# A change to a kernel

A Trainium2 kernel in raw Bass. Each change is traced through the code before it is run; then its result is given, and at the end why.

## The inputs

From the reference program:

~~~python
kernel_name = 'mk_vit_tower_d2_tok_img1024_r4_8de3d7'
~~~

The reference program's inputs, by name, type and shape:

~~~text
x: float32 [128, 3, 128, 128]
L0_tok_pixel_masks: float32 [4, 1, 168, 168]
L0_tok_conv_w: float32 [256, 3, 14, 14]
L0_tok_class_emb: float32 [256]
L0_tok_la_ln_q_g: float32 [256]
L0_tok_la_ln_q_b: float32 [256]
L0_tok_la_wq: float32 [256, 256]
L0_tok_la_ln_kv_g: float32 [256]
L0_tok_la_ln_kv_b: float32 [256]
L0_tok_la_wkv: float32 [256, 512]
L0_tok_la_proj_w: float32 [256, 256]
L0_tok_la_proj_b: float32 [256]
L0_tok_ga_ln_q_g: float32 [256]
L0_tok_ga_ln_q_b: float32 [256]
L0_tok_ga_wq: float32 [256, 256]
L0_tok_ga_ln_kv_g: float32 [256]
L0_tok_ga_ln_kv_b: float32 [256]
L0_tok_ga_wkv: float32 [256, 512]
L0_tok_ga_proj_w: float32 [256, 256]
L0_tok_ga_proj_b: float32 [256]
L0_tok_mod_w: float32 [256, 256]
L0_tok_mod_b: float32 [256]
L0_attn_Wq: float32 [256, 256]
L0_attn_bq: float32 [256]
L0_attn_Wk: float32 [256, 256]
L0_attn_bk: float32 [256]
L0_attn_Wv: float32 [256, 256]
L0_attn_bv: float32 [256]
L0_attn_Wo: float32 [256, 256]
L0_ffn_router_w: float32 [256, 8]
L0_ffn_w1: float32 [8, 256, 1024]
L0_ffn_b1: float32 [8, 1024]
L0_ffn_w2: float32 [8, 1024, 256]
L0_ffn_b2: float32 [8, 256]
L0_ffn_gamma: float32 [8, 256]
L0_ffn_beta: float32 [8, 256]
L1_attn_Wqkv: float32 [768, 256]
L1_attn_Wout: float32 [256, 256]
L1_ffn_base_W: float32 [256, 256]
L1_ffn_base_b: float32 [256]
L1_ffn_shared_A: float32 [16, 256]
L1_ffn_shared_B: float32 [256, 16]
L1_ffn_routed_A: float32 [6, 16, 256]
L1_ffn_routed_B: float32 [6, 256, 16]
L1_ffn_router_W: float32 [6, 256]
L1_ffn_router_b: float32 [6]
~~~

## The kernel

This version passes the check below. Parts that the changes do not touch are left out, as marked.

~~~python
from contextlib import ExitStack
import concourse.bass as bass
from concourse import mybir
ALU = mybir.AluOpType
ACT = mybir.ActivationFunctionType
AX = mybir.AxisListType.X
F32 = mybir.dt.float32
F32R = mybir.dt.float32r
U32 = mybir.dt.uint32
P = 128
C = 256
CH = C // P
NW = 9
NP = 9
KC = 5
KREST = 588 - 4 * P
GRP = 3
H8, DH8 = 8, 32
H16, D16 = 16, 16
T = NW + 1
QKV = 3 * C
E, FF = 8, 1024
FC = FF // P
BT = 2
NB = T // BT
BW = BT * P
PIECES = 8
# ... lines 28 to 32 left out
LAQ, LAKV, GAQ, GAKV = 0, 4, 8, 12
# ... lines 34 to 36 left out
def vision_tower(nc, d, out):
    ctx = ExitStack()
    with ctx:
        def sb(name, shape, dt=F32, scope=None):
            return (scope or ctx).enter_context(nc.sbuf_tensor(name, shape, dt))
        sems = {}
        def sem(name):
            if name not in sems:
                sems[name] = ctx.enter_context(nc.semaphore(name))
            return sems[name]
        pair = [ctx.enter_context(nc.psum_tensor(f"banks{2 * i}", [P, 2, 512], F32)) for i in range(4)]
        def bank(i, a=0, b=C):
            return pair[i // 2][:, i % 2, a:b]
        h = sb("h", [P, T * C])
# ... lines 51 to 63 stand in the diff
        wc_raw = sb("wc_raw", [P, KC, C], F32, tok)
        wc_hi = sb("wc_hi", [P, KC, C], F32R, tok)
# ... lines 66 to 73 left out
        xn = sb("xn", [P, NP * C], F32, tok)
        xg_hi = sb("xg_hi", [P, 2, C], F32R, tok)
        xg_lo = sb("xg_lo", [P, 2, C], F32R, tok)
        kv_sb = sb("kv_sb", [P, NP + 1, 2 * C], F32, tok)
        prod = sb("prod", [P, (NP + 1) * C], F32, tok)
        vprod = sb("vprod", [P, (NP + 1) * C], F32, tok)
        red = sb("red", [P, C], F32, tok)
        redn = sb("redn", [P, C], F32, tok)
# ... lines 82 to 87 stand in the diff
        den = sb("den", [P, H8], F32, tok)
        rden = sb("rden", [P, H8], F32, tok)
# ... lines 90 to 92 left out
        local = sb("local", [P, NW * C], F32, tok)
        w_q = sb("w_q", [P, CH, C], F32, tok)
        w_proj = sb("w_proj", [P, CH, C], F32, tok)
        w_mod = sb("w_mod", [P, CH, C], F32, tok)
        w_gq = sb("w_gq", [P, CH, C], F32, tok)
        w_gkv = sb("w_gkv", [P, CH, 2 * C], F32, tok)
        w_gproj = sb("w_gproj", [P, CH, C], F32, tok)
# ... lines 100 to 118 stand in the diff
        a_den = sb("a_den", [P, T * H16], F32, att)
        a_rden = sb("a_rden", [P, T * H16], F32, att)
        a_o = sb("a_o", [P, T * C], F32, att)
        a_oT = sb("a_oT", [P, 2, C], F32, att)
        att.close()
# ... lines 124 to 138 left out
        beta = sb("beta", [E, C], F32, moe)
        w_rt = sb("w_rt", [P, CH, E], F32, moe)
# ... lines 141 to 187 left out
        def phase(eng, n):
            eng.drain().then_inc(sem("phase_ended"), 1)
            eng.wait_ge(sem("phase_ended"), 5 * n)
# ... lines 191 to 194 left out
        def mm_rows(pe, dst, aT, w, a, b):
            for c in range(CH):
                last = pe.matmul(dst, aT[:, c * P:(c + 1) * P], w[:, c, a:b], start=(c == 0), stop=(c == CH - 1))
            return last
        def turn(pe, dst, src):
            for c in range(CH):
                last = pe.transpose(dst[:, c * P:(c + 1) * P], src[:, c * P:(c + 1) * P], ident[:, :])
            return last
        class Chain:
            def __init__(self, eng, name):
                self.eng, self.sem, self.n = eng, sem(name), 0
            def __call__(self, ins):
# ... lines 207 to 237 stand in the diff
            for c in range(CH):
                act.activation(dst[:, c * P:(c + 1) * P], src[:, c * P:(c + 1) * P], ACT.Identity,
                               scale=vecs[:, v + c:v + c + 1], bias=vecs[:, v + 2 + c:v + 3 + c]).then_inc(sem(name), 1)
        def load_x(sp, n, g):
            if n > 0:
                sp.wait_ge(sem("x_lo_made"), NP * (n - 1) + GRP * g + GRP)
# ... lines 244 to 254 left out
        def split_x_lo(pool, n, k):
            pool.wait_ge(sem("x_hi_made"), NP * n + k + 1)
            pool.tensor_tensor(x_lo[:, k, :], xraw[:, k].rearrange("p c b -> p (c b)"), x_hi[:, k, :],
                               ALU.subtract).then_inc(sem("x_lo_made"), 1)
# ... lines 259 to 264 stand in the diff
                last = mm3(pe, bank(k % 2), a, (wc_hi[:, c, :], wc_lo[:, c, :]), c == 0, c == KC - 1)
            last.then_inc(sem("conv_done"), 1)
        def copy_pe(act, n, k):
            if n > 0:
                act.wait_ge(sem("xn_made"), NP * (n - 1) + k + 1)
                act.wait_ge(sem("summed"), (NP - 1) * n)
            act.wait_ge(sem("conv_done"), NP * n + k + 1)
            act.activation(pe_sb[:, k * C:(k + 1) * C], bank(k % 2), ACT.Copy).then_inc(sem("pe_copied"), 1)
        def measure(dve, n, k):
            dve.wait_ge(sem("pe_copied"), NP * n + k + 1)
# ... lines 275 to 295 left out
            dve.tensor_scalar(veps[0][:, :], mv[0][:, :, 1], 1e-5, None, ALU.add).then_inc(sem("var_made"), 1)
        def normalize_patch(act, n, k):
            act.wait_ge(sem("nmr_made"), n + 1)
            if n > 0:
                act.wait_ge(sem("xT_done"), NP * (n - 1) + k + 1)
            normalize(act, xn[:, k * C:(k + 1) * C], pe_sb[:, k * C:(k + 1) * C], k).then_inc(sem("xn_made"), 1)
        def turn_patch(pe, n, k):
            pe.wait_ge(sem("xn_made"), NP * n + k + 1)
# ... lines 304 to 308 left out
                act.wait_ge(sem("kv_done"), NP * n + k + 1 - earlier(k, NP))
# ... lines 310 to 315 left out
        def project_kv(pe, n, k):
            pe.wait_ge(sem("xg_lo_made"), NP * n + k + 1)
            if n > 0 or k >= 2:
                pe.wait_ge(sem("kv_copied"), NP * n + k + 1 - earlier(k, NP))
            dst = bank(4 + k % 2, 0, 512)
            for c in range(CH):
                a = [x[:, k % 2, c * P:(c + 1) * P] for x in (xg_hi, xg_lo)]
                last = mm3(pe, dst, a, (wkv_hi[:, c, :], wkv_lo[:, c, :]), c == 0, c == CH - 1)
            last.then_inc(sem("kv_done"), 1)
        def copy_kv(act, n, k):
            if n > 0:
                act.wait_ge(sem("vprod_made"), n)
            act.wait_ge(sem("kv_done"), NP * n + k + 1)
            act.activation(kv_sb[:, k, :], bank(4 + k % 2, 0, 512), ACT.Copy).then_inc(sem("kv_copied"), 1)
        def normalize_red(act, n):
            act.wait_ge(sem("nmr_made"), n + 1)
# ... lines 332 to 339 left out
                act.wait_ge(sem("q_done"), n)
# ... lines 341 to 344 left out
            mm_rows(pe, bank(7), redT, w_q, 0, C).then_inc(sem("q_done"), 1)
        def copy_q(act, n):
            act.wait_ge(sem("q_done"), n + 1)
            if n > 0:
                act.wait_ge(sem("score_made"), n)
            act.activation(q_sb[:, :], bank(7), ACT.Copy, scale=C ** -0.5).then_inc(sem("q_made"), 1)
# ... lines 351 to 354 left out
        def over_keys(x):
            return x.unsqueeze(1).broadcast_to([P, NP, H8])
        def slots_of(n):
            return NP + 1 if n < NW else NP
        def score(dve, n):
# ... lines 360 to 367 stand in the diff
            dve.wait_ge(sem("score_link"), 4 * n + 2)
            links = 2
            if n < NW:
                dve.tensor_tensor(by_key(sc), by_key(sc), over_keys(sc[:, NP * H8:]), ALU.add)\
                   .then_inc(sem("score_link"), 1)
                dve.wait_ge(sem("score_link"), 4 * n + 3)
                links = 3
            dve.tensor_reduce(smax[:, :], by_head(sc), AX, ALU.max).then_inc(sem("score_link"), 1)
            dve.wait_ge(sem("score_link"), 4 * n + links + 1)
            dve.tensor_tensor(by_key(sc), by_key(sc), over_keys(smax[:, :]), ALU.subtract).then_inc(sem("score_made"), 1)
        def weigh(dve, n):
            dve.wait_ge(sem("exp_made"), n + 1)
            dve.tensor_reduce(den[:, :], by_head(pr), AX, ALU.add).then_inc(sem("weigh_link"), 1)
            dve.wait_ge(sem("weigh_link"), 2 * n + 1)
            dve.reciprocal(rden[:, :], den[:, :]).then_inc(sem("weigh_link"), 1)
            dve.wait_ge(sem("weigh_link"), 2 * n + 2)
            dve.tensor_tensor(by_key(attn), by_key(pr), over_keys(rden[:, :]), ALU.mult).then_inc(sem("attn_made"), 1)
# ... lines 385 to 392 stand in the diff
            ns = slots_of(n)
            dve.wait_ge(sem("vprod_made"), n + 1)
            if n > 0:
                dve.wait_ge(sem("aggT_done"), n)
            dve.tensor_reduce(agg[:, :], vprod[:, 0:ns * C].rearrange("p (k c) -> p c k", k=ns), AX, ALU.add)\
               .then_inc(sem("agg_made"), 1)
        def exponent(act, n):
            act.wait_ge(sem("score_made"), n + 1)
            act.activation(pr[:, :], sc[:, 0:NP * H8], ACT.Exp).then_inc(sem("exp_made"), 1)
        def turn_agg(pe, n):
            pe.wait_ge(sem("agg_made"), n + 1)
            if n < NW - 1:
                pe.wait_ge(sem("redT_made"), CH * (n + 2))
            else:
                pe.wait_ge(sem("aggT_copied"), n)
            turn(pe, bank(6), agg).then_inc(sem("aggT_done"), 1)
        def copy_aggT(act, n):
            act.wait_ge(sem("aggT_done"), n + 1)
            if n > 0:
                act.wait_ge(sem("proj_done"), n)
            act.activation(aggT[:, :], bank(6), ACT.Copy).then_inc(sem("aggT_copied"), 1)
        def project_agg(pe, n):
            pe.wait_ge(sem("aggT_copied"), n + 1)
            if n < NW - 1:
                pe.wait_ge(sem("q_made"), n + 2)
            else:
                pe.wait_ge(sem("local_made"), n)
            mm_rows(pe, bank(7), aggT, w_proj, 0, C).then_inc(sem("proj_done"), 1)
        def add_local(dve, n):
            dve.wait_ge(sem("residual_made"), n + 1)
# ... lines 423 to 428 stand in the diff
                    conv(pe, n + 1, k)
            for k in range(NP):
# ... lines 431 to 437 left out
                if not first and k == 5:
# ... lines 439 to 444 stand in the diff
            normalize_red(act, n)
            for k in range(NP):
                normalize_patch(act, n, k)
                if not last:
# ... lines 449 to 478 left out
                pool.wait_ge(sem("xn_made"), NP * (n + 1))
# ... lines 480 to 484 left out
        def round_dve(dve, n, first, last):
# ... lines 486 to 492 left out
            for k in range(NP):
# ... lines 494 to 496 left out
                if not last and k == 5:
                    shift_of(dve, n + 1)
                if not first and k == 2:
# ... lines 500 to 600 stand in the diff
        def seen(layer, name, count):
            return count + layer * ENDS.get(name, T)
# ... lines 603 to 627 left out
        def value_slot(t):
            if t in VALUES_ON_POOL:
                return a_prod[:, 2 + VALUES_ON_POOL.index(t) % 2, :]
            return a_prod[:, VALUES_ON_DVE.index(t) % 2, :]
        def wait_value_slot(eng, layer, t):
            mine = VALUES_ON_POOL if t in VALUES_ON_POOL else VALUES_ON_DVE
            i = mine.index(t)
# ... lines 635 to 641 stand in the diff
                pool.wait_ge(sem("a_qkv_made"), seen(layer, "qkv_made", 2 * t + 1))
                if i >= 2:
                    pool.wait_ge(sem("a_pool_prod_used"), before + i - 1)
                score_products(pool, kind, t, n, a_prod[:, 2 + i % 2, :]).then_inc(sem("a_pool_prod_made"), 1)
            for t in VALUES_ON_POOL:
                if t in (VALUES_ON_POOL[0], VALUES_ON_POOL[2]):
# ... lines 648 to 671 stand in the diff
                if t in SUMS_ON_DVE:
                    pe.wait_ge(sem("a_o_made"), len(SUMS_ON_DVE) * layer + SUMS_ON_DVE.index(t) + 1)
                    turn(pe, bank(t % 2), a_o[:, t * C:(t + 1) * C]).then_inc(sem("a_o_turned"), 1)
# ... lines 675 to 677 left out
                else:
                    summed = [q for q in VALUES_ON_DVE if q not in SUMS_ON_DVE]
                    pe.wait_ge(sem("a_dve_values_made"), len(summed) * layer + summed.index(t) + 1)
                ns = keys(layer, t)
                for c in range(CH):
                    for k in range(ns):
# ... lines 684 to 698 stand in the diff
                    pe.wait_ge(sem("a_h_made"), seen(layer, "h_made", t - 1))
                mm_rows(pe, bank(6 + t % 2), a_oT[:, t % 2, :], wo, 0, C).then_inc(sem("a_o_done"), 1)
            for t in range(T):
                turn_o(t)
# ... lines 703 to 730 stand in the diff
                act.activation(a_p[:, part], a_s[:, part], ACT.Exp, scale=D16 ** -0.5).then_inc(sem("a_exp_made"), 1)
            for t in range(T):
                act.wait_ge(sem("a_o_turned"), seen(layer, "o_turned", t + 1))
                if t >= 2:
# ... lines 735 to 751 stand in the diff
            late = []
# ... lines 753 to 761 left out
                    dve.wait_ge(sem("a_qkv_made"), seen(layer, "qkv_made", 2 * t + 1))
# ... lines 763 to 817 left out
            tile_stats(dve, "experts" if layer == 0 else "low rank", t, h_at(t))
# ... lines 819 to 842 left out
            pe.wait_ge(sem("moe_small_loaded"), 32)
# ... lines 844 to 871 left out
                    pe.wait_ge(sem("w_lo_made"), PIECES * (2 * ep + par + 1))
# ... lines 873 to 901 left out
        def load_expert(sp, e):
            rows_of = slice(e * P, (e + 1) * P)
            sp.dma_start(w1raw[e % 2][:, :], d["w1"][rows_of, :]).then_inc(sem(f"w_loaded{e % 2}"), 16)
            sp.dma_start(w2raw[e % 2][:, :], d["w2"][rows_of, :]).then_inc(sem(f"w_loaded{e % 2}"), 16)
        def load_vectors(sp, e):
            par = e % 2
            sp.dma_start(b1[par][:, :], d["b1"][:, e * FC:(e + 1) * FC]).then_inc(sem(f"v_loaded{par}"), 16)
            for dst, name in ((b2, "b2"), (gam, "gamma")):
                sp.dma_start(dst[par][:, :], d[name][:, e * C:(e + 1) * C].broadcast_to([P, C]))\
                  .then_inc(sem(f"v_loaded{par}"), 16)
# ... lines 912 to 929 left out
            pool.tensor_tensor(lo, raw, hi, ALU.subtract).then_inc(sem("w_lo_made"), 1)
        def act_experts(act):
            act.sem_inc(sem("gelu_made"), START["gelu_made"])
            normalized_scales(act, "experts")
            def norm(t):
                normalize(act, x2[:, t * C:(t + 1) * C], h_at(t), t, 1).then_inc(sem("x2_made"), 1)
# ... lines 936 to 949 left out
            def experts(ep, end):
# ... lines 951 to 962 left out
                        split_w_hi(act, ep + par, 1 - par, piece(j))
# ... lines 964 to 970 stand in the diff
            pool.wait_ge(sem("x2_made"), T)
            def block_input(ep, blk):
                par, b = divmod(blk, NB)
# ... lines 974 to 994 left out
                pool.tensor_tensor(h_at(BT * b, BT), h_at(BT * b, BT), gm[:, :], ALU.add).then_inc(sem("y_added"), 1)
                pool.wait_ge(sem("y_added"), n + 1)
            def experts(ep, end):
# ... lines 998 to 1080 left out
                dve.wait_ge(sem("y_added"), NB * (E - 1) + b + 1)
# ... lines 1082 to 1131 left out
            def norm(t):
                if t >= 2:
                    act.wait_ge(sem("z_turned"), t - 1)
                normalize(act, z_xn[:, t % 2, :], h_at(t), t, 1).then_inc(sem("z_xn_made"), 1)
# ... lines 1136 to 1184 left out
        def _(sp):
# ... lines 1186 to 1190 left out
            two = lambda name: d[name].rearrange("(c p) n -> p c n", p=P)
            sp.dma_start(wkv_raw[:, :, :], two("la_wkv")).then_inc(sem("wkv_loaded"), 16)
            sp.dma_start(vecs[:, :], d["vecs"]).then_inc(sem("wkv_loaded"), 16)
            sp.dma_start(rows[:, :], d["rows"].broadcast_to([P, len(ROWS) * C])).then_inc(sem("wkv_loaded"), 16)
            for dst, name in ((w_q, "la_wq"), (w_proj, "la_proj_w"), (w_mod, "mod_w"), (w_gq, "ga_wq"),
                              (w_gkv, "ga_wkv"), (w_gproj, "ga_proj_w")):
                sp.dma_start(dst[:, :, :], two(name)).then_inc(sem("tok_w_loaded"), 16)
# ... lines 1198 to 1222 stand in the diff
            sp.dma_start(z_base[:, :, :], two("base_w")).then_inc(sem("z_loaded"), 16)
            sp.dma_start(z_rows[:, :], d["z_rows"].broadcast_to([P, C + E6])).then_inc(sem("z_loaded"), 16)
# ... lines 1225 to 1229 left out
        def _(pool):
# ... lines 1231 to 1245 left out
            for n in range(1, NW - 2):
# ... lines 1247 to 1255 stand in the diff
            pool_experts(pool)
# ... lines 1257 to 1263 stand in the diff
            pe.wait_ge(sem("wc_made"), 2)
# ... lines 1265 to 1271 left out
            round_pe(pe, 0, True, False)
# ... lines 1273 to 1281 stand in the diff
            pe_experts(pe)
            phase(pe, 3)
            pe_attention(pe, 1)
            phase(pe, 4)
            pe_lora(pe)
        @block.scalar
        def _(act):
# ... lines 1289 to 1299 left out
            for c in range(CH):
                act.activation(wkv_hi[:, c, :], wkv_raw[:, c, :], ACT.Copy).then_inc(sem("wkv_hi_made"), 1)
            round_act(act, 0, True, False, False)
            for n in range(1, NW - 2):
# ... lines 1304 to 1312 stand in the diff
            act_experts(act)
            phase(act, 3)
            act_attention(act, 1)
            phase(act, 4)
            act_lora(act)
        @block.vector
        def _(dve):
# ... lines 1320 to 1338 left out
            for c in range(CH):
                dve.tensor_scalar(wkv_raw[:, c, :], wkv_raw[:, c, :], vecs[:, LAKV + c:LAKV + c + 1], None, ALU.mult)\
                   .then_inc(sem("wkv_scaled"), 1)
            shift_of(dve, 0)
            dve.wait_ge(sem("wkv_hi_made"), CH)
# ... lines 1344 to 1358 stand in the diff
            dve_experts(dve)
            phase(dve, 3)
            dve_attention(dve, 1)
            phase(dve, 4)
# ... lines 1363 to 1369 left out
    tok = lambda name: a["L0_tok_" + name]
# ... lines 1371 to 1405 left out
~~~

## The check

Each version is built for the chip and then run in the instruction-level simulator with its race detector on. The run must end, and the outputs must be finite and agree with the reference within bounds. A version can fail by a data race, a semaphore race, a deadlock, NaN or inf, wrong values, a read of memory that it has not written, or a refusal by the build. The simulator fills memory that was never written with NaN and refuses most reads of bytes that still belong to an earlier tile. The race detector takes semaphore waits and drains, with what follows from them, as order. Queue order serves between TensorE's matmuls and transposes, except in the row-tile case below; on another engine it does not order a compute instruction's write after an earlier compute instruction's read, whatever the distance. It also counts as data races, when nothing orders them, two engines on one PSUM bank and 32-partition quadrant, reads included; two matmuls from different row tiles of one tiling mode into one bank and quadrant; and two Pool instructions in which different Q7 cores both read or both write the same 16 partitions, the cores being counted from each operand's start partition. A wait on an engine's compute instruction covers its earlier compute instructions. Most reads of SBUF or PSUM bytes last written under another tensor's name are refused, padding included.

## Change 1, to the kernel above

~~~diff
--- before.py
+++ after.py
@@ -51,13 +51,13 @@
         ident = sb("ident", [P, P])
         iota = sb("iota", [P, 8])
         pick = sb("pick", [64, P], F32R)
-        stats = [sb(f"stats{i}", [P, T, 6]) for i in range(2)]
-        mv = [sb(f"mv{i}", [P, T, 2]) for i in range(2)]
-        veps = [sb(f"veps{i}", [P, T]) for i in range(2)]
+        stats = [sb(f"stats{i}", [P, T, 6]) for i in range(3)]
+        mv = [sb(f"mv{i}", [P, T, 2]) for i in range(3)]
+        veps = [sb(f"veps{i}", [P, T]) for i in range(3)]
         mhalf = sb("mhalf", [P, 10])
         spare = sb("spare", [P, 2])
-        rstd = [sb(f"rstd{i}", [P, T]) for i in range(2)]
-        nmr = [sb(f"nmr{i}", [P, T]) for i in range(2)]
+        rstd = [sb(f"rstd{i}", [P, T]) for i in range(3)]
+        nmr = [sb(f"nmr{i}", [P, T]) for i in range(3)]
         def h_at(t, n=1):
             return h[:, t * C:(t + n) * C]
         tok = ExitStack()
@@ -82,6 +82,7 @@
         red_sum = sb("red_sum", [P, C], F32, tok)
         redT = sb("redT", [P, C], F32, tok)
         q_sb = sb("q_sb", [P, C], F32, tok)
+        g_q = red_sum
         sc = sb("sc", [P, (NP + 1) * H8], F32, tok)
         smax = sb("smax", [P, H8], F32, tok)
         pr = sb("pr", [P, NP * H8], F32, tok)
@@ -100,19 +101,21 @@
         vecs = sb("vecs", [P, 2 * len(VECS)], F32, tok)
         rows = sb("rows", [P, len(ROWS) * C], F32, tok)
         localT = sb("localT", [P, 2, C], F32, tok)
-        gnT = sb("gnT", [P, 2, C], F32, tok)
+        gnT = wc_raw[:, 0:2, :]
         tok.close()
         w1raw = [sb(f"w1raw{i}", [P, CH * FF]) for i in range(2)]
         w2raw = [sb(f"w2raw{i}", [P, FC * C]) for i in range(2)]
+        a_w = [sb(f"a_w{i}", [P, CH, QKV]) for i in range(2)]
+        a_wo = [sb(f"a_wo{i}", [P, CH, C]) for i in range(2)]
         att = ExitStack()
-        a_w = [sb(f"a_w{i}", [P, CH, QKV], F32, att) for i in range(2)]
-        a_wo = [sb(f"a_wo{i}", [P, CH, C], F32, att) for i in range(2)]
         a_bias = sb("a_bias", [64, QKV], F32, att)
         bias_r = sb("bias_r", [64, QKV], F32R, att)
         a_xn = sb("a_xn", [P, 2, C], F32, att)
         a_xT = sb("a_xT", [P, 2, C], F32, att)
         a_qkv = sb("a_qkv", [P, T, QKV], F32, att)
         a_prod = sb("a_prod", [P, 4, T * C], F32, att)
+        g_kv = a_prod[:, 0:2, :].rearrange("p a b -> p (a b)")[:, 0:NW * 2 * C]\
+            .rearrange("p (n c) -> p n c", n=NW)
         a_s = sb("a_s", [P, T * T * H16], F32, att)
         a_p = sb("a_p", [P, T * T * H16], F32, att)
         a_max = sb("a_max", [P, T * H16], F32, att)
@@ -207,31 +210,35 @@
                 ins.then_inc(self.sem, 1)
                 self.n += 1
                 self.eng.wait_ge(self.sem, self.n)
-        LN = ["class", "attention 0", "experts", "attention 1", "low rank"]
-        def ln_place(which):
-            return NW + LN.index(which), 1 - LN.index(which) % 2
-        def inverse_std(pool, n, i=0):
+        SET = {"class": 1, "attention 0": 2, "experts": 1, "attention 1": 0, "low rank": 1}
+        BEFORE = {"class": 0, "attention 0": 0, "experts": 1, "attention 1": NW, "low rank": 2}
+        BATCHES = [("class", 0, NW), ("attention 0", 0, NW - 1), ("class", NW, T), ("attention 0", NW - 1, T),
+                   ("experts", 0, T), ("attention 1", 0, T), ("low rank", 0, T)]
+        def batch_of(which, part):
+            n = [i for i, b in enumerate(BATCHES) if b[0] == which][part]
+            return (NW + n,) + BATCHES[n][1:] + (SET[which],)
+        def inverse_std(pool, n, a=0, b=T, i=0):
             pool.wait_ge(sem("var_made"), n + 1)
-            pool.tensor_tensor(rstd[i][:, :], veps[i][:, :], mhalf[:, :], ALU.pow).then_inc(sem("rstd_made"), 1)
-        def shift_of(dve, n, i=0):
+            pool.tensor_tensor(rstd[i][:, a:b], veps[i][:, a:b], mhalf[:, a:b], ALU.pow).then_inc(sem("rstd_made"), 1)
+        def shift_of(dve, n, a=0, b=T, i=0):
             dve.wait_ge(sem("rstd_made"), n + 1)
-            dve.scalar_tensor_tensor(out=nmr[i][:, :], in0=mv[i][:, :, 0], scalar=-1.0, in1=rstd[i][:, :],
+            dve.scalar_tensor_tensor(out=nmr[i][:, a:b], in0=mv[i][:, a:b, 0], scalar=-1.0, in1=rstd[i][:, a:b],
                                      op0=ALU.mult, op1=ALU.mult).then_inc(sem("nmr_made"), 1)
         def tile_stats(dve, which, t, src):
-            n, i = ln_place(which)
+            i = SET[which]
             dve.bn_stats(stats[i][:, t, :], src).then_inc(sem(f"stats_made{i}"), 1)
-            dve.wait_ge(sem(f"stats_made{i}"), T * stats_before(which) + t + 1)
+            dve.wait_ge(sem(f"stats_made{i}"), T * BEFORE[which] + t + 1)
             dve.tensor_copy(spare[:, 0:1], spare[:, 1:2]).then_inc(sem("spacer"), 1)
             dve.bn_aggr(mv[i][:, t, :], stats[i][:, t, :]).then_inc(sem(f"aggr_made{i}"), 1)
-        def stats_before(which):
-            return (0, NW, 1, NW + 1, 2)[LN.index(which)]
-        def end_stats(dve, which):
-            n, i = ln_place(which)
-            dve.wait_ge(sem(f"aggr_made{i}"), T * (stats_before(which) + 1))
-            dve.tensor_scalar(veps[i][:, :], mv[i][:, :, 1], 1e-5, None, ALU.add).then_inc(sem("var_made"), 1)
-            shift_of(dve, n, i)
-        def normalized_scales(act, which):
-            act.wait_ge(sem("nmr_made"), NW + LN.index(which) + 1)
+        def add_eps(dve, which, part):
+            n, a, b, i = batch_of(which, part)
+            dve.wait_ge(sem(f"aggr_made{i}"), T * BEFORE[which] + b)
+            dve.tensor_scalar(veps[i][:, a:b], mv[i][:, a:b, 1], 1e-5, None, ALU.add).then_inc(sem("var_made"), 1)
+        def end_stats(dve, which, part=0):
+            add_eps(dve, which, part)
+            shift_of(dve, *batch_of(which, part))
+        def normalized_scales(act, which, part=0):
+            act.wait_ge(sem("nmr_made"), batch_of(which, part)[0] + 1)
         def normalize(act, dst, src, t, i=0):
             return act.activation(dst, src, ACT.Identity, scale=rstd[i][:, t:t + 1], bias=nmr[i][:, t:t + 1])
         def affine(act, dst, src, v, name):
@@ -259,6 +266,8 @@
         def conv(pe, n, k):
             if n > 0 or k >= 2:
                 pe.wait_ge(sem("pe_copied"), NP * n + k + 1 - earlier(k, NP))
+            if k < 2 and n >= 4:
+                pe.wait_ge(sem("localT_made" if k == 0 else "patch_made"), n - 3)
             pe.wait_ge(sem("x_lo_made"), NP * n + k + 1)
             for c in range(KC):
                 a = [x[:, k, c * P:(c + 1) * P] for x in (x_hi, x_lo)]
@@ -360,8 +369,9 @@
             ns = slots_of(n)
             dve.wait_ge(sem("kv_copied"), NP * (n + 1))
             dve.wait_ge(sem("q_made"), n + 1)
-            dve.tensor_tensor(prod[:, 0:ns * C].rearrange("p (k c) -> p k c", k=ns), kv_sb[:, 0:ns, 0:C],
-                              q_sb[:, :].unsqueeze(1).broadcast_to([P, ns, C]), ALU.mult).then_inc(sem("score_link"), 1)
+            q, kv = (q_sb, kv_sb) if n < NW else (g_q, g_kv)
+            dve.tensor_tensor(prod[:, 0:ns * C].rearrange("p (k c) -> p k c", k=ns), kv[:, 0:ns, 0:C],
+                              q[:, :].unsqueeze(1).broadcast_to([P, ns, C]), ALU.mult).then_inc(sem("score_link"), 1)
             dve.wait_ge(sem("score_link"), 4 * n + 1)
             dve.tensor_reduce(sc[:, 0:ns * H8], prod[:, 0:ns * C].rearrange("p (x d) -> p x d", d=DH8), AX, ALU.add)\
                .then_inc(sem("score_link"), 1)
@@ -385,8 +395,9 @@
         def value_prod(pool, n):
             ns = slots_of(n)
             pool.wait_ge(sem("attn_made"), n + 1)
+            kv = kv_sb if n < NW else g_kv
             pool.tensor_tensor(vprod[:, 0:ns * C].rearrange("p (k h d) -> p k h d", k=ns, d=DH8),
-                               kv_sb[:, 0:ns, C:2 * C].rearrange("p k (h d) -> p k h d", d=DH8),
+                               kv[:, 0:ns, C:2 * C].rearrange("p k (h d) -> p k h d", d=DH8),
                                by_key(attn, ns).unsqueeze(3).broadcast_to([P, ns, H8, DH8]), ALU.mult)\
                 .then_inc(sem("vprod_made"), 1)
         def aggregate(dve, n):
@@ -423,6 +434,26 @@
             dve.wait_ge(sem("proj_done"), n + 1)
             dve.tensor_tensor(local[:, bass.ds(n * C, C)], bank(7), local[:, bass.ds(n * C, C)], ALU.add)\
                .then_inc(sem("local_made"), 1)
+        def turn_local(pe, n, b=0):
+            pe.wait_ge(sem("local_made"), n + 1)
+            if b == 0:
+                pe.wait_ge(sem("pe_copied"), NP * min(n + 4, NW))
+            else:
+                pe.wait_ge(sem("aggT_copied"), n + 1)
+            turn(pe, bank(b), local[:, n * C:(n + 1) * C]).then_inc(sem("local_turned"), 1)
+        def copy_localT(dve, n, b=0):
+            dve.wait_ge(sem("local_turned"), n + 1)
+            if n >= 2:
+                dve.wait_ge(sem("mod_done"), n - 1)
+            dve.tensor_copy(localT[:, n % 2, :], bank(b)).then_inc(sem("localT_made"), 1)
+        def project_mod(pe, n, b=1):
+            pe.wait_ge(sem("localT_made"), n + 1)
+            mm_rows(pe, bank(b), localT[:, n % 2, :], w_mod, 0, C).then_inc(sem("mod_done"), 1)
+        def token_out(dve, n, b=1):
+            dve.wait_ge(sem("mod_done"), n + 1)
+            dve.tensor_tensor(h_at(n), bank(b), rows[:, C:2 * C], ALU.add).then_inc(sem("patch_made"), 1)
+            dve.wait_ge(sem("patch_made"), n + 1)
+            tile_stats(dve, "attention 0", n, h_at(n))
         def round_pe(pe, n, first, last):
             if not last:
                 for k in range(NP):
@@ -439,6 +470,10 @@
                     turn_agg(pe, n - 1)
                 if not first and k == 7:
                     project_agg(pe, n - 1)
+                if n >= 2 and k == 2:
+                    turn_local(pe, n - 2)
+                if n >= 2 and k == 6:
+                    project_mod(pe, n - 2)
             project_kv(pe, n, NP - 1)
         EARLY = 5
         def round_act(act, n, first, last, second_last):
@@ -500,101 +535,158 @@
                     aggregate(dve, n - 1)
                 if not first and k == 7:
                     add_local(dve, n - 1)
+                if n >= 2 and k == 4:
+                    copy_localT(dve, n - 2)
                 if not first and k == 8:
                     local_stats(dve, n - 1)
-        def pe_global(pe):
-            def turns(s):
-                pe.wait_ge(sem("ga_xn_made"), s + 1)
-                if s >= 2:
-                    pe.wait_ge(sem("gnT_made"), CH * (s - 1))
-                turn(pe, bank(2 + s % 2), redn[:, :] if s == 0 else xn[:, (s - 1) * C:s * C]).then_inc(sem("ga_turned"), 1)
-                if s:
+            if n >= 2:
+                token_out(dve, n - 2)
+        def local_stats(dve, n):
+            dve.wait_ge(sem("local_made"), n + 1)
+            tile_stats(dve, "class", n + 1, local[:, n * C:(n + 1) * C])
+        def turn_g(pe, s):
+            pe.wait_ge(sem("ga_xn_made"), s + 1)
+            if s >= 2:
+                pe.wait_ge(sem("gnT_made"), CH * (s - 1))
+            if s == NW:
+                pe.wait_ge(sem("localT_made"), NW)
+            dst = bank(6) if s == NW else bank(2 + s % 2)
+            turn(pe, dst, redn[:, :] if s == 0 else xn[:, (s - 1) * C:s * C]).then_inc(sem("ga_turned"), 1)
+        def project_g(pe, s):
+            pe.wait_ge(sem("gnT_made"), CH * (s + 1))
+            if s == 0:
+                pe.wait_ge(sem("kv_copied"), NP * NW)
+                mm_rows(pe, bank(4), gnT[:, 0, :], w_gq, 0, C).then_inc(sem("q_done"), 1)
+                return
+            if s == 2:
+                pe.wait_ge(sem("q_made"), NW + 1)
+            elif s == NW:
+                pe.wait_ge(sem("patch_made"), NW)
+            elif s >= 3:
+                pe.wait_ge(sem("kv_copied"), NP * NW + s - 2)
+            dst = bank(7, 0, 2 * C) if s == NW else bank(4 + s % 2, 0, 2 * C)
+            mm_rows(pe, dst, gnT[:, s % 2, :], w_gkv, 0, 2 * C).then_inc(sem("kv_done"), 1)
+        def pe_end(pe):
+            turn_local(pe, NW - 2)
+            turn_g(pe, 0)
+            project_mod(pe, NW - 2)
+            for s in range(NW):
+                if s + 1 < NW:
+                    turn_g(pe, s + 1)
+                project_g(pe, s)
+                if s == 5:
+                    turn_agg(pe, NW - 1)
+                if s == 6:
+                    project_agg(pe, NW - 1)
+            pe.wait_ge(sem("patch_made"), NW - 1)
+            pe.wait_ge(sem("kv_copied"), NP * NW + NW - 1)
+            pe_start_attention(pe, 0)
+            for t in range(NW - 1):
+                project_tile(pe, 0, t, t + 1 < NW - 1)
+                if t == 0:
+                    turn_local(pe, NW - 1, 6)
+                if t == 1:
                     pe.wait_ge(sem("local_made"), NW)
-                    if s >= 3:
-                        pe.wait_ge(sem("localT_made"), s - 2)
-                    turn(pe, bank(s % 2), local[:, (s - 1) * C:s * C]).then_inc(sem("local_turned"), 1)
-            turns(0)
-            for s in range(1 + NW):
-                if s < NW:
-                    turns(s + 1)
-                pe.wait_ge(sem("gnT_made"), CH * (s + 1))
-                if s == 0:
-                    mm_rows(pe, bank(4), gnT[:, 0, :], w_gq, 0, C).then_inc(sem("q_done"), 1)
-                    continue
-                if s == 2:
-                    pe.wait_ge(sem("q_made"), NW + 1)
-                elif s >= 3:
-                    pe.wait_ge(sem("kv_copied"), NP * NW + s - 2)
-                mm_rows(pe, bank(4 + s % 2, 0, 2 * C), gnT[:, s % 2, :], w_gkv, 0, 2 * C).then_inc(sem("kv_done"), 1)
-                pe.wait_ge(sem("localT_made"), s)
-                if s >= 3:
-                    pe.wait_ge(sem("patch_made"), s - 2)
-                mm_rows(pe, bank(6 + s % 2), localT[:, s % 2, :], w_mod, 0, C).then_inc(sem("mod_done"), 1)
+                    project_mod(pe, NW - 1, 7)
+                if t == 2:
+                    turn_g(pe, NW)
+                if t == 3:
+                    project_g(pe, NW)
             pe.wait_ge(sem("agg_made"), NW + 1)
-            pe.wait_ge(sem("patch_made"), NW)
+            pe.wait_ge(sem("kv_copied"), NP * NW + NW)
             turn(pe, bank(6), agg).then_inc(sem("aggT_done"), 1)
             pe.wait_ge(sem("aggT_copied"), NW + 1)
             mm_rows(pe, bank(7), aggT, w_gproj, 0, C).then_inc(sem("proj_done"), 1)
-        def act_global(act):
-            normalized_scales(act, "class")
+        def norm_g(act, s):
+            normalize(act, xn[:, (s - 1) * C:s * C], local[:, (s - 1) * C:s * C], s, 1).then_inc(sem("ga_xn_made"), 1)
+        def affine_g(act, s):
+            act.wait_ge(sem("ga_turned"), s + 1)
+            if s == 2:
+                act.wait_ge(sem("q_done"), NW + 1)
+            elif s >= 3:
+                act.wait_ge(sem("kv_done"), NP * NW + s - 2)
+            affine(act, gnT[:, s % 2, :], bank(6) if s == NW else bank(2 + s % 2), GAQ if s == 0 else GAKV, "gnT_made")
+        def copy_gkv(act, s):
+            act.wait_ge(sem("kv_done"), NP * NW + s)
+            act.activation(g_kv[:, s - 1, :], bank(7, 0, 2 * C) if s == NW else bank(4 + s % 2, 0, 2 * C), ACT.Copy)\
+               .then_inc(sem("kv_copied"), 1)
+        def act_end(act):
+            normalized_scales(act, "class", 0)
             act.wait_ge(sem("redT_done"), NW)
-            normalize(act, redn[:, :], rows[:, 3 * C:4 * C], NW, 1).then_inc(sem("ga_xn_made"), 1)
-            def norm(s):
-                normalize(act, xn[:, (s - 1) * C:s * C], local[:, (s - 1) * C:s * C], s - 1, 1).then_inc(sem("ga_xn_made"), 1)
-            norm(1)
-            for s in range(1 + NW):
-                act.wait_ge(sem("ga_turned"), s + 1)
-                if s == 2:
+            normalize(act, redn[:, :], rows[:, 3 * C:4 * C], 0, 1).then_inc(sem("ga_xn_made"), 1)
+            norm_g(act, 1)
+            for s in range(NW):
+                affine_g(act, s)
+                if s + 2 < NW:
+                    norm_g(act, s + 2)
+                if s == 1:
                     act.wait_ge(sem("q_done"), NW + 1)
-                elif s >= 3:
-                    act.wait_ge(sem("kv_done"), NP * NW + s - 2)
-                affine(act, gnT[:, s % 2, :], bank(2 + s % 2), GAQ if s == 0 else GAKV, "gnT_made")
-                if s + 2 <= NW:
-                    norm(s + 2)
-                if s == 1:
-                    copy_q_global(act)
+                    act.activation(g_q[:, :], bank(4), ACT.Copy, scale=C ** -0.5).then_inc(sem("q_made"), 1)
                 if s >= 2:
                     copy_gkv(act, s - 1)
-            copy_gkv(act, NW)
-            exponent(act, NW)
+                if s == 2:
+                    exponent(act, NW - 1)
+                if s == 6:
+                    copy_aggT(act, NW - 1)
+            copy_gkv(act, NW - 1)
+            normalized_scales(act, "attention 0", 0)
+            norm_x(act, 0, 0)
+            norm_x(act, 0, 1)
+            for t in range(NW - 1):
+                copy_xT(act, 0, t)
+                if t + 2 < NW - 1:
+                    norm_x(act, 0, t + 2)
+                if t == 1:
+                    normalized_scales(act, "class", 1)
+                    norm_g(act, NW)
+                if t:
+                    copy_qkv(act, 0, t - 1)
+                if t == 3:
+                    affine_g(act, NW)
+                if t == 4:
+                    copy_gkv(act, NW)
+                if t == 6:
+                    exponent(act, NW)
+            copy_qkv(act, 0, NW - 2)
             copy_aggT(act, NW)
-        def copy_q_global(act):
-            act.wait_ge(sem("q_done"), NW + 1)
-            act.wait_ge(sem("vprod_made"), NW)
-            act.activation(q_sb[:, :], bank(4), ACT.Copy, scale=C ** -0.5).then_inc(sem("q_made"), 1)
-        def copy_gkv(act, s):
-            act.wait_ge(sem("kv_done"), NP * NW + s)
-            act.activation(kv_sb[:, s - 1, :], bank(4 + s % 2, 0, 2 * C), ACT.Copy).then_inc(sem("kv_copied"), 1)
-        def local_stats(dve, n):
-            dve.wait_ge(sem("local_made"), n + 1)
-            tile_stats(dve, "class", n, local[:, n * C:(n + 1) * C])
-        def dve_global(dve):
+            normalized_scales(act, "attention 0", 1)
+            norm_x(act, 0, NW - 1)
+            norm_x(act, 0, NW)
+        def pool_end(pool):
+            inverse_std(pool, *batch_of("class", 0))
+            inverse_std(pool, *batch_of("attention 0", 0))
+            value_prod(pool, NW - 1)
+            inverse_std(pool, *batch_of("class", 1))
+            value_prod(pool, NW)
+            inverse_std(pool, *batch_of("attention 0", 1))
+        def dve_end(dve):
+            add_eps(dve, "class", 0)
+            copy_localT(dve, NW - 2)
+            shift_of(dve, *batch_of("class", 0))
+            score(dve, NW - 1)
+            token_out(dve, NW - 2)
+            add_eps(dve, "attention 0", 0)
+            weigh(dve, NW - 1)
+            shift_of(dve, *batch_of("attention 0", 0))
+            split_bias(dve)
+            aggregate(dve, NW - 1)
+            add_local(dve, NW - 1)
             local_stats(dve, NW - 1)
-            tile_stats(dve, "class", NW, rows[:, 3 * C:4 * C])
-            end_stats(dve, "class")
-            for s in range(1, 1 + NW):
-                dve.wait_ge(sem("local_turned"), s)
-                if s >= 3:
-                    dve.wait_ge(sem("mod_done"), s - 2)
-                dve.tensor_copy(localT[:, s % 2, :], bank(s % 2)).then_inc(sem("localT_made"), 1)
-                if s >= 2:
-                    patch_out(dve, s - 1)
-            patch_out(dve, NW)
+            add_eps(dve, "class", 1)
+            copy_localT(dve, NW - 1, 6)
+            shift_of(dve, *batch_of("class", 1))
+            token_out(dve, NW - 1, 7)
+            dve.tensor_tensor(redT[:, :], rows[:, 2 * C:3 * C], rows[:, 3 * C:4 * C], ALU.add).then_inc(sem("cls_bias"), 1)
             score(dve, NW)
             weigh(dve, NW)
             aggregate(dve, NW)
-            dve.tensor_tensor(redT[:, :], rows[:, 2 * C:3 * C], rows[:, 3 * C:4 * C], ALU.add).then_inc(sem("cls_bias"), 1)
             dve.wait_ge(sem("cls_bias"), 1)
             dve.wait_ge(sem("proj_done"), NW + 1)
             dve.tensor_tensor(h_at(NW), bank(7), redT[:, :], ALU.add).then_inc(sem("patch_made"), 1)
             dve.wait_ge(sem("patch_made"), NW + 1)
             tile_stats(dve, "attention 0", NW, h_at(NW))
-        def patch_out(dve, s):
-            dve.wait_ge(sem("mod_done"), s)
-            dve.tensor_tensor(h_at(s - 1), bank(6 + s % 2), rows[:, C:2 * C], ALU.add).then_inc(sem("patch_made"), 1)
-            dve.wait_ge(sem("patch_made"), s)
-            tile_stats(dve, "attention 0", s - 1, h_at(s - 1))
-        ENDS = {"w_loaded": 48, "qkv_made": 2 * T, "s_made": 2, "exp_made": 2, "p_made": 2}
+            end_stats(dve, "attention 0", 1)
+        ENDS = {"qkv_made": 2 * T, "s_made": 2, "exp_made": 2, "p_made": 2}
         HALF = T // 2
         VALUES_ON_POOL = (0, 2, 5, 8)
         SUMS_ON_DVE = (1, 3, 6, 9)
@@ -635,7 +727,8 @@
             if i >= 2:
                 eng.wait_ge(sem("a_o_turned"), seen(layer, "o_turned", mine[i - 2] + 1))
         def pool_attention(pool, layer):
-            inverse_std(pool, *ln_place(f"attention {layer}"))
+            if layer == 1:
+                inverse_std(pool, *batch_of("attention 1", 0))
             jobs = pool_jobs(layer)
             before = len(pool_jobs(0)) * layer
             for i, (t, kind, n) in enumerate(jobs):
@@ -648,24 +741,32 @@
                     pool.wait_ge(sem("a_p_made"), seen(layer, "p_made", 1 + t // HALF))
                 wait_value_slot(pool, layer, t)
                 value_products(pool, layer, t, value_slot(t)).then_inc(sem("a_pool_values_made"), 1)
-        def pe_attention(pe, layer):
-            w, wo = a_w[layer], a_wo[layer]
-            pe.wait_ge(sem("a_w_loaded"), seen(layer, "w_loaded", 48 if layer == 0 else 32))
+        def pe_start_attention(pe, layer):
             if layer == 0:
+                pe.wait_ge(sem("a_w_loaded"), 80)
                 pe.wait_ge(sem("ones_made"), 5)
                 pe.wait_ge(sem("bias_split"), 2)
-            def turn_x(t):
-                pe.wait_ge(sem("a_xn_made"), seen(layer, "xn_made", t + 1))
-                if t >= 2:
-                    pe.wait_ge(sem("a_xT_made"), seen(layer, "xT_made", t - 1))
-                turn(pe, bank(t % 2), a_xn[:, t % 2, :]).then_inc(sem("a_turned"), 1)
-            def project(dst, t, a, b):
+            turn_x(pe, layer, 0)
+        def turn_x(pe, layer, t):
+            pe.wait_ge(sem("a_xn_made"), seen(layer, "xn_made", t + 1))
+            if t >= 2:
+                pe.wait_ge(sem("a_xT_made"), seen(layer, "xT_made", t - 1))
+            turn(pe, bank(t % 2), a_xn[:, t % 2, :]).then_inc(sem("a_turned"), 1)
+        def project_tile(pe, layer, t, turn_next):
+            if turn_next:
+                turn_x(pe, layer, t + 1)
+            pe.wait_ge(sem("a_xT_made"), seen(layer, "xT_made", t + 1))
+            if t >= 2:
+                pe.wait_ge(sem("a_qkv_made"), seen(layer, "qkv_made", 2 * (t - 1)))
+            for dst, a, b in ((bank(2 + t % 2, 0, 2 * C), 0, 2 * C), (bank(4 + t % 2), 2 * C, 3 * C)):
                 if layer == 0:
                     pe.matmul(dst, pick[:, :], bias_r[:, a:b], start=True, stop=False)
                 for c in range(CH):
-                    last = pe.matmul(dst, a_xT[:, t % 2, c * P:(c + 1) * P], w[:, c, a:b],
+                    last = pe.matmul(dst, a_xT[:, t % 2, c * P:(c + 1) * P], a_w[layer][:, c, a:b],
                                      start=(layer == 1 and c == 0), stop=(c == CH - 1))
-                return last
+            last.then_inc(sem("a_qkv_done"), 1)
+        def pe_attention(pe, layer):
+            wo = a_wo[layer]
             def turn_o(t):
                 if t >= 2:
                     pe.wait_ge(sem("a_oT_made"), seen(layer, "oT_made", t - 1))
@@ -684,15 +785,12 @@
                         last = pe.matmul(bank(t % 2, c * P, (c + 1) * P), value_slot(t)[:, k * C + c * P:k * C + (c + 1) * P],
                                          ident[:, :], start=(k == 0), stop=(k == ns - 1))
                 last.then_inc(sem("a_o_turned"), 1)
-            turn_x(0)
-            for t in range(T):
-                if t + 1 < T:
-                    turn_x(t + 1)
-                pe.wait_ge(sem("a_xT_made"), seen(layer, "xT_made", t + 1))
-                if t >= 2:
-                    pe.wait_ge(sem("a_qkv_made"), seen(layer, "qkv_made", 2 * (t - 1)))
-                project(bank(2 + t % 2, 0, 2 * C), t, 0, 2 * C)
-                project(bank(4 + t % 2), t, 2 * C, 3 * C).then_inc(sem("a_qkv_done"), 1)
+            if layer == 1:
+                pe_start_attention(pe, layer)
+            else:
+                turn_x(pe, 0, NW - 1)
+            for t in range(NW - 1 if layer == 0 else 0, T):
+                project_tile(pe, layer, t, t + 1 < T)
             def project_o(t):
                 pe.wait_ge(sem("a_oT_made"), seen(layer, "oT_made", t + 1))
                 if t >= 2:
@@ -703,28 +801,31 @@
                 if t:
                     project_o(t - 1)
             project_o(T - 1)
+        def norm_x(act, layer, t):
+            if t >= 2:
+                act.wait_ge(sem("a_turned"), seen(layer, "turned", t - 1))
+            normalize(act, a_xn[:, t % 2, :], h_at(t), t, SET[f"attention {layer}"]).then_inc(sem("a_xn_made"), 1)
+        def copy_xT(act, layer, t):
+            act.wait_ge(sem("a_turned"), seen(layer, "turned", t + 1))
+            if t >= 2:
+                act.wait_ge(sem("a_qkv_done"), seen(layer, "qkv_done", t - 1))
+            act.activation(a_xT[:, t % 2, :], bank(t % 2), ACT.Copy).then_inc(sem("a_xT_made"), 1)
+        def copy_qkv(act, layer, t):
+            act.wait_ge(sem("a_qkv_done"), seen(layer, "qkv_done", t + 1))
+            act.activation(a_qkv[:, t, 0:2 * C], bank(2 + t % 2, 0, 2 * C), ACT.Copy).then_inc(sem("a_qkv_made"), 1)
+            act.activation(a_qkv[:, t, 2 * C:3 * C], bank(4 + t % 2), ACT.Copy).then_inc(sem("a_qkv_made"), 1)
         def act_attention(act, layer):
-            normalized_scales(act, f"attention {layer}")
-            def norm(t):
-                if t >= 2:
-                    act.wait_ge(sem("a_turned"), seen(layer, "turned", t - 1))
-                normalize(act, a_xn[:, t % 2, :], h_at(t), t).then_inc(sem("a_xn_made"), 1)
-            def copy_qkv(t):
-                act.wait_ge(sem("a_qkv_done"), seen(layer, "qkv_done", t + 1))
-                act.activation(a_qkv[:, t, 0:2 * C], bank(2 + t % 2, 0, 2 * C), ACT.Copy).then_inc(sem("a_qkv_made"), 1)
-                act.activation(a_qkv[:, t, 2 * C:3 * C], bank(4 + t % 2), ACT.Copy).then_inc(sem("a_qkv_made"), 1)
-            norm(0)
-            norm(1)
-            for t in range(T):
-                act.wait_ge(sem("a_turned"), seen(layer, "turned", t + 1))
-                if t >= 2:
-                    act.wait_ge(sem("a_qkv_done"), seen(layer, "qkv_done", t - 1))
-                act.activation(a_xT[:, t % 2, :], bank(t % 2), ACT.Copy).then_inc(sem("a_xT_made"), 1)
+            if layer == 1:
+                normalized_scales(act, "attention 1")
+                norm_x(act, 1, 0)
+                norm_x(act, 1, 1)
+            for t in range(NW - 1 if layer == 0 else 0, T):
+                copy_xT(act, layer, t)
                 if t + 2 < T:
-                    norm(t + 2)
-                if t:
-                    copy_qkv(t - 1)
-            copy_qkv(T - 1)
+                    norm_x(act, layer, t + 2)
+                if t and (layer == 1 or t > NW - 1):
+                    copy_qkv(act, layer, t - 1)
+            copy_qkv(act, layer, T - 1)
             for g in range(2):
                 part = slice(g * HALF * T * H16, (g + 1) * HALF * T * H16)
                 act.wait_ge(sem("a_s_made"), seen(layer, "s_made", g + 1))
@@ -735,17 +836,15 @@
                     act.wait_ge(sem("a_o_done"), seen(layer, "o_done", t - 1))
                 act.activation(a_oT[:, t % 2, :], bank(t % 2), ACT.Copy).then_inc(sem("a_oT_made"), 1)
         def split_bias(dve):
-            dve.wait_ge(sem("a_w_loaded"), 48)
+            dve.wait_ge(sem("a_w_loaded"), 80)
             dve.tensor_copy(bias_r[:, :], a_bias[:, :]).then_inc(sem("bias_split"), 1)
             dve.wait_ge(sem("bias_split"), 1)
             dve.tensor_tensor(bias_r[32:64, :], a_bias[32:64, :], bias_r[32:64, :], ALU.subtract)\
                .then_inc(sem("bias_split"), 1)
         def dve_attention(dve, layer):
             link = Chain(dve, f"a{layer}_link")
-            end_stats(dve, f"attention {layer}")
-            if layer == 0:
-                split_bias(dve)
-            else:
+            if layer == 1:
+                end_stats(dve, "attention 1")
                 link(dve.memset(a_s[:, :], NEG4))
             pooled = len(pool_jobs(0)) * layer
             mine = 0
@@ -964,7 +1063,7 @@
             for ep in range(E // 2):
                 experts(ep, ep == E // 2 - 1)
         def pool_experts(pool):
-            inverse_std(pool, *ln_place("experts"))
+            inverse_std(pool, *batch_of("experts", 0))
             pool.sem_inc(sem("gm_made"), START["gm_made"])
             for i in range(PIECES):
                 split_w_lo(pool, 0, 0, i)
@@ -1198,25 +1297,25 @@
             with sp.Fori(1, NW) as n:
                 for g in range(NP // GRP):
                     load_x(sp, n, g)
-            phase(sp, 1)
+            sp.wait_ge(sem("x_lo_made"), NP * NW)
             for layer in range(2):
                 sp.dma_start(a_w[layer][:, :, :], two(f"qkv_w{layer}")).then_inc(sem("a_w_loaded"), 16)
                 sp.dma_start(a_wo[layer][:, :, :], two(f"o_w{layer}")).then_inc(sem("a_w_loaded"), 16)
-                if layer == 0:
-                    for e in range(2):
-                        load_expert(sp, e)
-                    sp.dma_start(a_bias[:, :], d["qkv_b"].broadcast_to([64, QKV])).then_inc(sem("a_w_loaded"), 16)
-                    phase(sp, 2)
-                    sp.dma_start(w_rt[:, :, :], two("router_w")).then_inc(sem("moe_small_loaded"), 16)
-                    sp.dma_start(beta[:, :], d["beta"]).then_inc(sem("moe_small_loaded"), 16)
-                    for e in range(2):
-                        load_vectors(sp, e)
-                    for e in range(2, E):
-                        sp.wait_ge(sem("w_lo_made"), PIECES * (e - 1))
-                        load_expert(sp, e)
-                        sp.wait_ge(sem("y_added"), NB * (e - 1))
-                        load_vectors(sp, e)
-                    phase(sp, 3)
+            sp.dma_start(a_bias[:, :], d["qkv_b"].broadcast_to([64, QKV])).then_inc(sem("a_w_loaded"), 16)
+            phase(sp, 1)
+            for e in range(2):
+                load_expert(sp, e)
+            phase(sp, 2)
+            sp.dma_start(w_rt[:, :, :], two("router_w")).then_inc(sem("moe_small_loaded"), 16)
+            sp.dma_start(beta[:, :], d["beta"]).then_inc(sem("moe_small_loaded"), 16)
+            for e in range(2):
+                load_vectors(sp, e)
+            for e in range(2, E):
+                sp.wait_ge(sem("w_lo_made"), PIECES * (e - 1))
+                load_expert(sp, e)
+                sp.wait_ge(sem("y_added"), NB * (e - 1))
+                load_vectors(sp, e)
+            phase(sp, 3)
             phase(sp, 4)
             sp.dma_start(z_w[:, :, :], two("z_w")).then_inc(sem("z_loaded"), 16)
             sp.dma_start(z_b[:, :], d["z_b"]).then_inc(sem("z_loaded"), 16)
@@ -1247,9 +1346,7 @@
                 round_pool(pool, n, False, False, False)
             round_pool(pool, NW - 2, False, False, True)
             round_pool(pool, NW - 1, False, True, False)
-            value_prod(pool, NW - 1)
-            inverse_std(pool, *ln_place("class"))
-            value_prod(pool, NW)
+            pool_end(pool)
             phase(pool, 1)
             pool_attention(pool, 0)
             phase(pool, 2)
@@ -1257,7 +1354,7 @@
             phase(pool, 3)
             pool_attention(pool, 1)
             phase(pool, 4)
-            inverse_std(pool, *ln_place("low rank"))
+            inverse_std(pool, *batch_of("low rank", 0))
         @block.tensor
         def _(pe):
             pe.wait_ge(sem("consts_made"), 3)
@@ -1273,9 +1370,7 @@
             for n in range(1, NW - 1):
                 round_pe(pe, n, False, False)
             round_pe(pe, NW - 1, False, True)
-            turn_agg(pe, NW - 1)
-            project_agg(pe, NW - 1)
-            pe_global(pe)
+            pe_end(pe)
             phase(pe, 1)
             pe_attention(pe, 0)
             phase(pe, 2)
@@ -1304,9 +1399,7 @@
                 round_act(act, n, False, False, False)
             round_act(act, NW - 2, False, False, True)
             round_act(act, NW - 1, False, True, False)
-            exponent(act, NW - 1)
-            copy_aggT(act, NW - 1)
-            act_global(act)
+            act_end(act)
             phase(act, 1)
             act_attention(act, 0)
             phase(act, 2)
@@ -1344,15 +1437,12 @@
             for c in range(CH):
                 dve.tensor_tensor(wkv_lo[:, c, :], wkv_raw[:, c, :], wkv_hi[:, c, :], ALU.subtract)\
                    .then_inc(sem("wkv_lo_made"), 1)
+            tile_stats(dve, "class", 0, rows[:, 3 * C:4 * C])
             round_dve(dve, 0, True, False)
             for n in range(1, NW - 1):
                 round_dve(dve, n, False, False)
             round_dve(dve, NW - 1, False, True)
-            score(dve, NW - 1)
-            weigh(dve, NW - 1)
-            aggregate(dve, NW - 1)
-            add_local(dve, NW - 1)
-            dve_global(dve)
+            dve_end(dve)
             phase(dve, 1)
             dve_attention(dve, 0)
             phase(dve, 2)
~~~

### Trace

1. The hunks in order.
- `stats`, `mv`, `veps`, `rstd`, `nmr` go from two sets to three.
- `g_q` aliases `red_sum`, and `gnT` aliases `wc_raw[:, 0:2, :]`.
- `a_w`, `a_wo` leave scope `att`. `g_kv` is a view of `a_prod`.
- The `SET`/`BEFORE`/`BATCHES` tables replace `LN`; `conv` gains a wait.
- `score` and `value_prod` choose `g_kv`/`g_q` at n = 9.
- Token output moves into the rounds, on banks 0 and 1.
- The global stage becomes `*_end`, which also runs attention 0 for tiles 0 to 7 before phase 1.
- The `a_w_loaded` target becomes 80, and SP loads after `x_lo_made` 81.

2. Statistics counters. Rounds use batches 0 to 8. `batch_of` gives class 9, attention 0 10, class second part 11, attention 0 second part 12, then 13, 14, 15. `dve_end` adds epsilon in the order 9, 10, 11, 12. `pool_end` inverts in that order, and the shifts follow it. Set 1 serves class, experts, low rank with `BEFORE` 0, 1, 2. Set 0 serves nine rounds, then attention 1 with 9. Class tile 0 is `rows`, tile s is local s-1, and `norm_g` passes s. The first class batch waits for `aggr_made1` 9, that is rows and locals 0 to 7; `local_stats(7)` runs in round 8. The counts agree.

3. Banks 0 and 1 in the rounds: can `conv` overwrite a token result? Tile m, for m up to 5, is turned in round m+2 after `pe_copied` 9(m+4), when conv(m+3, ·) has been copied. The next writer is conv(m+4, ·), which waits for `localT_made` m+1 on bank 0 and `patch_made` m+1 on bank 1, as n-3 says. First trip: m = 0 in round 2, conv(4) waits for 1. Round 8 has no conv: project_mod(6) follows token_out(5)'s read of bank 1 through `localT_made` 7, whose DVE instruction stands after token_out(5), so the wait covers it. project_mod(7) comes after `ga_xn_made` 1, which rests on `nmr_made` 10, issued on DVE after token_out(6). Closed.

4. Does turn_local at k == 2 deadlock on `pe_copied`? The convs for the next round precede it on PE, and each conv k>=2 already needs the copy of k-2. So ACT must make those copies without this round's turns. The exact place of copies 7 and 8 is in left-out lines; the printed loop, normalize_patch then `if not last:`, shows no dependence on a turn.

5. Global loop, banks 2 to 5. At s = 0, `kv_copied` 81 frees banks 4 and 5. s = 2 waits for `q_made` 10. s = 3 waits for `kv_copied` 82, made by ACT in trip 2. ACT trip 3 waits for `kv_done` 82, so `gnT` slot 1 has been read. At PE s = 5, `turn_agg(8)` needs `agg_made` 9. DVE reaches it through exponent(8) in ACT trip 2, Pool batch 10 then value_prod(8), and `split_bias` on the SP loads. None needs later PE work. At s = 6, project_agg waits for `aggT_copied` 9, and ACT trip 6 needs only project_g(5) and turn_g(6), both issued before. No cycle.

6. Overlapped attention. The waits on `patch_made` 8 and `kv_copied` 89 free banks 1, 4, 5; project_g(8) already required `gnT_made` 18 for banks 2, 3. Bank 6 passes from aggT (`aggT_copied` 9) to local 8, then to turn_g(9) (`localT_made` 9), then to the final turn (`kv_copied` 90). Bank 7 passes through `local_made` 9, `patch_made` 9, `kv_copied` 90. ACT trip 1 makes `ga_xn_made` 10 before PE trip 2 needs it. ACT trip 3 needs turn_g(9) from PE trip 2. ACT trip 4 needs `kv_done` 90 from PE trip 3. ACT trip 6 needs score(9), hence `kv_copied` 90. The later norm_x(9) needs `a_turned` 8, which tiles 0 to 7 gave. After phase 1 tiles 8 and 9 continue without a repeated copy.

7. DMA counts: two layers of two loads plus the bias make 5 × 16 = 80. All waits ask for the full total, which the Trainium skill's DMA page requires before data may be taken as landed.

8. Early writes over `tok` memory. `w1raw` and `w2raw` take 32768 bytes, `a_w` and `a_wo` 16384, so these lie at 32768 to 49152 of the freed area, and `a_bias` to 52224. What lies there is in lines 66 to 73, left out. With wc parts 15360 and wkv parts 12288 first, xraw (23040 bytes) would span 27648 to 50688, which suits the `x_lo_made` 81 wait. `a_bias` would then reach 1536 bytes into `x_hi` slot 0. Is conv(8,0) finished? In `round_act`, printed `normalize_red` comes first and the splits can only follow in or after the patch loop. If x_hi(8,8) is split after copy_pe(8,0), `x_lo_made` 81 implies conv(8,0). This rests partly on unseen lines.

9. `g_kv` starts 40960 bytes past 49152, at 90112, and ends at 108544. On the same layout it covers the `x_lo` tail, `pe_sb` and the first part of `xn`. Slots 7 and 8 meet `xn` slots 0 and 1, which PE turned before `kv_done` 89. `pe_sb` reads ended before `redT_done` 9. `g_kv` is written and read as `a_prod`, so no foreign name appears. `bias_r`, `a_xn`, `a_xT`, `a_qkv` fall on `x_hi`/`x_lo`, dead once conv(8, ·) is done.

10. Aliases. `red_sum` is last read for round 8's redn, and ACT waits for `redT_done` 9 before it writes `g_q`. `wc_raw` was consumed before the rounds, and w1raw, which lies on it, loads after phase 1. The 16 KiB more in the moe scope cannot be totalled from the printed lines.

11. Weighed: no printed count or bank handover fails. The riskiest new access is the SP load of `a_w` and `a_bias` before phase 1, closed by `sp.wait_ge(sem("x_lo_made"), NP * NW)` as far as the layout can be inferred. A data race there is the main remaining risk; the forecast is a pass.

Verdict before the run: it passes the check (chance of passing: 76 in 100).

### Result

The version passed the check.

## Why change 1 passed

A near version deadlocked:

~~~text
DeadlockException: Deadlock detected!
simulate(): machine quiescent with 12 timeline(s) still parked — deadlock:
  Core 0: ACT waits for PE, PE waits for ACT.
  The program has branches, so an instruction said to be still to come may never run.
  Core 0: ACT is stuck at I-10555 (EventSemaphore, just before kernel.py:424): aggT_done (Sem160) is 9 and must be >= 10. PE I-3783 (Matmult, kernel.py:204) would add 1, but comes 12 instructions after I-3769, where PE is stuck.
[cut]
~~~

From that version to this one:

~~~diff
--- before.py
+++ after.py
@@ -582,5 +582,5 @@
             pe.wait_ge(sem("kv_copied"), NP * NW + NW - 1)
             pe_start_attention(pe, 0)
-            for t in range(NW):
+            for t in range(NW - 1):
                 project_tile(pe, 0, t, t + 1 < NW - 1)
                 if t == 0:
@@ -593,6 +593,4 @@
                 if t == 3:
                     project_g(pe, NW)
-                if t == NW - 2:
-                    turn_x(pe, 0, NW - 1)
             pe.wait_ge(sem("agg_made"), NW + 1)
             pe.wait_ge(sem("kv_copied"), NP * NW + NW)
@@ -635,5 +633,5 @@
             norm_x(act, 0, 0)
             norm_x(act, 0, 1)
-            for t in range(NW):
+            for t in range(NW - 1):
                 copy_xT(act, 0, t)
                 if t + 2 < NW - 1:
@@ -648,12 +646,11 @@
                 if t == 4:
                     copy_gkv(act, NW)
-                if t == NW - 2:
+                if t == 6:
                     exponent(act, NW)
-                if t == NW - 2:
-                    copy_qkv(act, 0, t)
-                    copy_aggT(act, NW)
-                    normalized_scales(act, "attention 0", 1)
-                    norm_x(act, 0, NW - 1)
-                    norm_x(act, 0, NW)
+            copy_qkv(act, 0, NW - 2)
+            copy_aggT(act, NW)
+            normalized_scales(act, "attention 0", 1)
+            norm_x(act, 0, NW - 1)
+            norm_x(act, 0, NW)
         def pool_end(pool):
             inverse_std(pool, *batch_of("class", 0))
@@ -792,6 +789,6 @@
                 pe_start_attention(pe, layer)
             else:
-                turn_x(pe, 0, NW)
-            for t in range(NW if layer == 0 else 0, T):
+                turn_x(pe, 0, NW - 1)
+            for t in range(NW - 1 if layer == 0 else 0, T):
                 project_tile(pe, layer, t, t + 1 < T)
             def project_o(t):
@@ -823,9 +820,9 @@
                 norm_x(act, 1, 0)
                 norm_x(act, 1, 1)
-            for t in range(NW if layer == 0 else 0, T):
+            for t in range(NW - 1 if layer == 0 else 0, T):
                 copy_xT(act, layer, t)
                 if t + 2 < T:
                     norm_x(act, layer, t + 2)
-                if t:
+                if t and (layer == 1 or t > NW - 1):
                     copy_qkv(act, layer, t - 1)
             copy_qkv(act, layer, T - 1)
~~~

The easiest place to break is the join between the eight early attention tiles and the class token. Tile 8 belongs to the batch `("attention 0", NW - 1, T)`, which also covers tile 9. Tile 9's statistics need `proj_done` 10, and so PE's last `turn(pe, bank(6), agg)`. PE must therefore issue that turn before anything that needs tile 8's normalization.

`for t in range(NW - 1):` in `pe_end` stops at tile 7, and `turn_x(pe, 0, NW - 1)` stands in `pe_attention`, after phase 1. ACT can then run `copy_aggT(act, NW)`, the scales and `norm_x(act, 0, NW - 1)` in that order.

The near version called `turn_x(pe, 0, NW - 1)` inside the loop at t = 7. It needs `a_xn_made` 9. ACT makes that only after `copy_aggT(act, NW)`, which the message shows stuck with `aggT_done` at 9, needing 10. The missing increment is I-3783, a Matmult still ahead of PE's stopping point I-3769. The part of the message shown does not name PE's semaphore; `a_xn_made` is the likely one. Dropping that call alone would still leave `project_tile` for t = 8 waiting for `a_xT_made` 9 (not run). The rule is the code's own wait order on two in-order queues.

On a chip. No chip run of this version is shown, and a pass in the simulator leaves that open.

The trace in hindsight. The forecast was right. Step 6 decides: it follows the early tiles, bank 6 and the final turn, and leaves tiles 8 and 9 to run after phase 1. It does not test the edge that broke the near version, `aggT_done` 10 before `a_xn_made` 9.

Step 9 is false in "Slots 7 and 8 meet `xn` slots 0 and 1". On its own layout `xn` starts at 105984 and `g_kv` ends at 108544, so 2560 bytes overlap and the first half of slot 2 is met too. `turn_g(3)` has read that slot before `kv_done` 89, so the conclusion stands. Step 5's "needs only project_g(5) and turn_g(6)" leaves out `turn_agg(8)`: in trip 6 `copy_aggT(act, NW - 1)` also waits for `aggT_done` 9. PE issues that turn at s = 5, so there is still no cycle.

Steps 4, 8, 9 and 10 rest partly on left-out lines. The pass settles for the checker the early `a_bias` load, the aliases and the space.

To carry over. When a stage is split so that part of it runs ahead of a barrier, trace which tiles share a statistics batch with a late result, and check that the engine producing that result issues it before its own first wait on anything derived from the batch.
